# A change to a kernel

A Trainium2 kernel in raw Bass. Each change is traced through the code before it is run; then its result is given, and at the end why.

## The inputs

From the reference program:

~~~python
kernel_name = 'mk_vit_tower_d2_tok_img1024_r4_daf3ff'
~~~

The reference program's inputs, by name, type and shape:

~~~text
x: float32 [32, 3, 96, 96]
L0_tok_ln1_g: float32 [768]
L0_tok_ln1_b: float32 [768]
L0_tok_W_proj: float32 [768, 256]
L0_tok_b_proj: float32 [256]
L0_tok_ln2_g: float32 [256]
L0_tok_ln2_b: float32 [256]
L0_tok_cls_token: float32 [1, 1, 256]
L0_tok_pos_emb: float32 [1, 37, 256]
L0_attn_W_qkv: float32 [1536, 256]
L0_attn_W_proj: float32 [256, 512]
L0_attn_lambda_q1: float32 [16]
L0_attn_lambda_q2: float32 [16]
L0_attn_lambda_k1: float32 [16]
L0_attn_lambda_k2: float32 [16]
L0_ffn_w_gate: float32 [768, 256]
L0_ffn_w_up: float32 [768, 256]
L0_ffn_w_down: float32 [256, 768]
L1_attn_Wq: float32 [256, 256]
L1_attn_Wk: float32 [256, 256]
L1_attn_Wv: float32 [256, 256]
L1_attn_g_scale: float32 []
L1_ffn_Wq: float32 [256, 256]
L1_ffn_routers: float32 [255, 256]
L1_ffn_leaf_keys: float32 [256, 256]
L1_ffn_leaf_values: float32 [256, 256]
L1_ffn_Wout_w: float32 [256, 256]
L1_ffn_Wout_b: float32 [256]
~~~

## The kernel

This version passes the check below. Parts that the changes do not touch are left out, as marked.

~~~python
from contextlib import ExitStack
import math
import numpy as np
import concourse.bass as bass
from concourse import mybir
F32 = mybir.dt.float32
I16 = mybir.dt.int16
U16 = mybir.dt.uint16
ALU = mybir.AluOpType
ACT = mybir.ActivationFunctionType
AX = mybir.AxisListType
P = 128
IMGS = 32
PATCH = 36
TOK = PATCH + 1
NT = IMGS * TOK
CH = 4
CI = IMGS // CH
CT = CI * TOK
CP = CI * PATCH
PAIRS = CI // 2
ED = 256
ET = ED // P
PD = 768
PT6 = PD // P
HEADS = 16
# ... lines 27 to 30 left out
GAP = 64
PW = GAP + TOK
# ... lines 33 to 37 left out
C_ID, C_BD, C_MASK, C_COS, C_SIN, C_END = 0, 128, 256, 264, 301, 338
V_G1, V_B1, V_BP, V_G2, V_B2, V_CLS, V_WB, V_POS, V_END = 0, 6, 12, 14, 16, 18, 20, 22, 22 + 2 * TOK
def bc(ap, shape):
    return ap.to_broadcast(shape)
# ... lines 42 to 44 left out
        def sb(name, shape, dt=F32):
            return top.enter_context(nc.sbuf_tensor(name, shape, dt))
        K = {}
        K["h"] = sb("h", [P, ET, NT])
        K["xn"] = sb("xn", [P, ET, NT])
# ... lines 50 to 54 left out
        K["w1qk"] = sb("w1qk_sb", [P, ET, 2 * ED])
# ... lines 56 to 60 left out
        K["mask1"] = sb("mask1", [P, HT])
# ... lines 62 to 65 left out
        K["pr"] = sb("pr", [P, 4 * HT * GAP])
        K["vx"] = sb("vx", [P, CI, 2, HT * 32])
# ... lines 68 to 80 left out
def tokenizer(nc, K, xT, wtok, vecs, lams, gsc, cst, wqkT, wvT, wprojT, w_up, w_gate, w_down, w1qkT, w1vT):
    h, cs, vec, ident = K["h"], K["cst"], K["vec"], K["ident"]
    with ExitStack() as st:
        def sb(name, shape, dt=F32):
            return st.enter_context(nc.sbuf_tensor(name, shape, dt))
        def ps(name, shape):
            return st.enter_context(nc.psum_tensor(name, shape, F32))
        def sem(name):
            return st.enter_context(nc.semaphore(name))
# ... lines 90 to 95 left out
        sq = sb("t_sq", [P, PT6, CP])
# ... lines 97 to 108 left out
        raw = sb("raw_w", [P, 3, IT * ED])
# ... lines 110 to 135 left out
        sq_ready = sem("sq_ready")
# ... lines 137 to 216 left out
                def project(c):
                    pe.wait_ge(xc_ready, c + 1)
                    if c >= 2:
                        pe.wait_ge(zr_ready, c - 1)
                    for t in range(ET):
                        for k in range(PT6):
                            last = nc.tensor.matmul(p_z[:, c % 2, t, 0:CP], wg[:, k, t * P:(t + 1) * P],
                                                    xc[:, c % 2, k, :], start=(k == 0), stop=(k == PT6 - 1))
                    last.then_inc(z_ready, 1)
# ... lines 226 to 296 left out
                def square(c):
                    act.wait_ge(xc_ready, c + 1)
                    if c >= 1:
                        act.wait_ge(qs_half, c)
                    nc.scalar.activation(sq[:], xc[:, c % 2], ACT.Square).then_inc(sq_ready, 1)
# ... lines 302 to 431 left out
                nc.vector.tensor_scalar(K["mask1"][:], cs[:, C_MASK:C_MASK + HT], K["neglam"][:, 1:2], None, ALU.mult)
# ... lines 433 to 462 left out
def layernorm(nc, K, name, nth):
    h, xn = K["h"], K["xn"]
    with ExitStack() as st:
        def sb(n, shape, dt=F32):
            return st.enter_context(nc.sbuf_tensor(f"{name}_{n}", shape, dt))
        xc = sb("xc", [P, CH, ET, CT])
        sq = sb("sq", [P, CH, ET, CT])
# ... lines 470 to 511 left out
def diff_attention(nc, K):
    h, xn, cs, ident = K["h"], K["xn"], K["cst"], K["ident"]
    NU = ET * PAIRS
    BW = HT * TOK
    with ExitStack() as st:
        def sb(n, shape, dt=F32):
            return st.enter_context(nc.sbuf_tensor(f"da_{n}", shape, dt))
        def ps(n, shape):
            return st.enter_context(nc.psum_tensor(f"da_{n}", shape, F32))
        def sem(n):
            return st.enter_context(nc.semaphore(f"da_{n}"))
        xg, vx = K["xg"], K["vx"]
        pr = K["pr"][:].rearrange("p (s a b) -> p s a b", s=4, b=GAP)
# ... lines 525 to 528 left out
        kx = sb("kx", [P, ET, 2, CI, HT, TOK])
        vt = sb("vt", [P, PAIRS, 512])
        ex = sb("ex", [P, 4, 2 * HT, TOK])
        pts = sb("pts", [P, 2, 4 * PW])
        ot = sb("ot", [P, 4, CT])
        mx = sb("mx", [P, 2, 2 * HT])
        sm = sb("sm", [P, 2, 2 * HT])
        rc = sb("rc", [P, 4, 2 * HT])
        p_s = ps("p_s", [P, 2, 2, 512])
        p_t = ps("p_t", [P, 512])
        p_o = ps("p_o", [P, 512])
        p_v = ps("p_v", [P, 2, 512])
        xg_ready = sem("xg_ready")
        qk_ready = sem("qk_ready")
        rot_ready = sem("rot_ready")
        rot_used = sem("rot_used")
        kx_dve = sem("kx_dve")
        kx_act = sem("kx_act")
        v_ready = sem("v_ready")
        vt_ready = sem("vt_ready")
        vx_ready = sem("vx_ready")
        s_ready = sem("s_ready")
        max_ready = sem("max_ready")
        sub_ready = sem("sub_ready")
        exp_ready = sem("exp_ready")
        sum_ready = sem("sum_ready")
        inv_ready = sem("inv_ready")
        rc_ready = sem("rc_ready")
        norm_ready = sem("norm_ready")
        p_ready = sem("p_ready")
        pt_ready = sem("pt_ready")
        pts_ready = sem("pts_ready")
        pv_ready = sem("pv_ready")
        ot_ready = sem("ot_ready")
        y_ready = sem("y_ready")
        h_done = sem("h_done")
        JOBS = [("k", 0), ("q", 0), ("k", 1), ("q", 1)]
        def span(c):
            return bass.ds(c * CT, CT)
        with nc.Block() as block:
            @block.gpsimd
            def _(pool):
# ... lines 571 to 581 left out
                def units(c, first=False):
                    for u in range(NU):
                        e = ex[0:PW, u % 4]
                        pool.wait_ge(rc_ready, c * NU + u + 1)
                        nc.gpsimd.tensor_tensor(e, e, bc(rc[0:PW, u % 4].unsqueeze(2), [PW, 2 * HT, TOK]),
                                                ALU.mult).then_inc(norm_ready, 1)
                        pool.wait_ge(norm_ready, c * NU + u + 1)
                        if not first or u >= 4:
                            pool.wait_ge(pt_ready, c * NU + u - 4 + 1 + 1)
                        nc.gpsimd.tensor_tensor(pr[0:PW, u % 4, :, 0:TOK], e[:, 0:HT], e[:, HT:2 * HT],
                                                ALU.add).then_inc(p_ready, 1)
# ... lines 593 to 610 left out
            def _(pe):
                def job(c, j, first=False):
# ... lines 613 to 624 left out
                def values(c, p, first=False):
                    if p == 0:
                        pe.wait_ge(xg_ready, c + 1)
                        if not first:
                            pe.wait_ge(h_done, c)
                    if p >= 2:
                        pe.wait_ge(vt_ready, c * PAIRS + p - 1)
                    for k in range(ET):
                        both = xg[:, k, 2 * p:2 * p + 2, :].rearrange("p a b -> p (a b)")
                        last = nc.tensor.matmul(p_v[0:PW, p % 2, :], both[:, 0:PW], K["wv"][:, k, :],
                                                start=(k == 0), stop=(k == ET - 1))
                    last.then_inc(v_ready, 1)
                def scores(c, u):
# ... lines 638 to 646 left out
                    for m in range(2):
                        img = 2 * p + m
# ... lines 649 to 654 left out
                def turn(c, u):
                    pe.wait_ge(p_ready, c * NU + u + 1 + 1)
                    pe.wait_ge(pts_ready, c * NU + u + 1)
                    for hp in range(4):
                        src = pr[0:PW, u % 4, 2 * hp:2 * hp + 2, :].rearrange("p a b -> p (a b)")
                        last = nc.tensor.transpose(p_t[0:PW, hp * PW:(hp + 1) * PW], src[:, 0:PW], ident[0:PW, 0:PW])
                    last.then_inc(pt_ready, 1)
                def attend(c, u):
# ... lines 663 to 677 left out
                def project(c, t, more=True):
                    if t == 0:
                        pe.wait_ge(ot_ready, c * NU + NU + 1)
                        if more:
                            pe.wait_ge(vt_ready, (c + 2) * PAIRS)
                    for k in range(4):
                        last = nc.tensor.matmul(p_v[:, t, 0:CT], K["wp"][:, k, t * P:(t + 1) * P],
                                                ot[:, k, :], start=(k == 0), stop=(k == 3))
                    if t == ET - 1:
                        last.then_inc(y_ready, 1)
                def steps(c, lo, hi, first=False, more=True):
# ... lines 689 to 713 left out
            def _(act):
                def gather(c):
                    nc.scalar.copy(xg[:, :, :, 0:TOK],
                                   xn[:, :, span(c)].rearrange("p t (a b) -> p t a b", b=TOK)).then_inc(xg_ready, 1)
                def expand(c, t, heads):
                    act.wait_ge(rot_used, c * 8 + 4 * t + 2 + 1)
                    for hh in heads:
                        for half in range(2):
                            last = nc.scalar.activation(
                                kx[:, t, half, :, hh, :], kr[:, t, half].rearrange("p (a b) -> p a b", b=TOK),
                                ACT.Copy, scale=K["mask0"][:, hh:hh + 1])
                        last.then_inc(kx_act, 1)
                def values(c, p):
                    if p == 0:
                        act.wait_ge(vx_ready, c * (PAIRS * 4 * 16) + 1)
                    act.wait_ge(v_ready, c * PAIRS + p + 1)
                    nc.scalar.copy(vt[0:PW, p, :], p_v[0:PW, p % 2, :]).then_inc(vt_ready, 1)
                def steps(c, lo, hi, more=True):
# ... lines 732 to 765 left out
            def _(dve):
# ... lines 767 to 777 left out
                def expand(c, t, heads):
                    dve.wait_ge(rot_used, c * 8 + 4 * t + 2 + 1)
                    for hh in heads:
                        for half in range(2):
                            last = nc.vector.tensor_scalar(
                                kx[:, t, half, :, hh, :], kr[:, t, half].rearrange("p (a b) -> p a b", b=TOK),
                                K["mask0"][:, hh:hh + 1], None, ALU.mult)
                        last.then_inc(kx_dve, 1)
                def steps(c, lo, hi, first=False, more=True):
                    for s in range(lo, hi):
                        if s < NU:
                            dve.wait_ge(s_ready, c * NU + s + 1)
                            sc = p_s[0:PW, s % 2, :, 0:BW].rearrange("p a (b c) -> p a b c", c=TOK)
                            nc.vector.tensor_reduce(mx[0:PW, s % 2].rearrange("p (a b) -> p a b", a=2), sc,
                                                    AX.X, ALU.max).then_inc(max_ready, 1)
                            dve.wait_ge(max_ready, c * NU + s + 1)
                            if not first:
                                dve.wait_ge(p_ready, c * NU + s - 4 + 1 + 1)
                            nc.vector.tensor_tensor(
                                ex[0:PW, s % 4].rearrange("p (a b) c -> p a b c", a=2), sc,
                                bc(mx[0:PW, s % 2].rearrange("p (a b) -> p a b", a=2).unsqueeze(3), [PW, 2, HT, TOK]),
                                ALU.subtract).then_inc(sub_ready, 1)
                        if 1 <= s <= NU:
                            u = s - 1
                            dve.wait_ge(exp_ready, c * NU + u + 1)
                            nc.vector.tensor_reduce(sm[0:PW, u % 2], ex[0:PW, u % 4], AX.X, ALU.add).then_inc(sum_ready, 1)
                            dve.wait_ge(sum_ready, c * NU + u + 1)
                            nc.vector.reciprocal(rc[0:PW, u % 4], sm[0:PW, u % 2]).then_inc(inv_ready, 1)
                            dve.wait_ge(inv_ready, c * NU + u + 1)
                            nc.vector.tensor_scalar(rc[0:PW, u % 4, HT:2 * HT], rc[0:PW, u % 4, HT:2 * HT],
                                                    K["neglam"][0:PW, 0:1], None, ALU.mult).then_inc(rc_ready, 1)
                        if s < 4:
                            expand(c, 1, [s])
                        if s >= NU and more:
                            rotate(c + 1, s - NU)
                        if s == NU + 1 and more:
                            expand(c + 1, 0, range(4))
                def add(c):
                    dve.wait_ge(y_ready, c + 1 + 1)
                    nc.vector.tensor_tensor(h[:, :, span(c)], h[:, :, span(c)], p_v[:, :, 0:CT], ALU.add).then_inc(h_done, 1)
                rotate(0, 0)
                rotate(0, 1)
                expand(0, 0, range(4))
                rotate(0, 2)
                rotate(0, 3)
                steps(0, 0, 4, first=True)
                with dve.Fori(0, CH - 1) as i:
                    steps(i, 4, NU + 4)
                    steps(i + 1, 0, 4)
                    add(i)
                steps(CH - 1, 4, NU + 4, more=False)
                add(CH - 1)
def quantised_ffn(nc, K):
    h, xn, ident = K["h"], K["xn"], K["ident"]
    with ExitStack() as st:
        def sb(n, shape, dt=F32):
            return st.enter_context(nc.sbuf_tensor(f"ff_{n}", shape, dt))
        def sem(n):
            return st.enter_context(nc.semaphore(f"ff_{n}"))
# ... lines 837 to 839 left out
        uq = sb("uq", [P, IT, NT], I16)
        sg = sb("sg", [P, 2, NT])
        sq = sb("sq", [P, 2, NT], U16)
        xq = sb("xq", [P, ET, NT], I16)
        oq = sb("oq", [P, 2, IT, CT], I16)
        of = gate[:].rearrange("p a b -> p (a b)")[:, 0:2 * IT * CT].rearrange("p (s a b) -> p s a b", s=2, b=CT)
        part = sb("part", [P, 4, IT * CH])
        pmax = sb("pmax", [P, 8])
        grow = sb("grow", [1, 8])
        sc = sb("sc", [P, 24])
        onesr = sb("onesr", [1, P])
        p_t = st.enter_context(nc.psum_tensor("ff_t", [P, 512], F32))
# ... lines 852 to 858 stand in the diff
        spread = sem("spread")
        scale = sem("scale")
        xq_int = sem("xq_int")
        x_ready = sem("x_ready")
        gu_ready = sem("gu_ready")
        gu_copied = sem("gu_copied")
        gu_max = sem("gu_max")
        gq_ready = sem("gq_ready")
        uq_ready = sem("uq_ready")
        sg_ready = sem("sg_ready")
        sq_ready = sem("sq_ready")
        act_ready = sem("act_ready")
# ... lines 871 to 878 left out
        h_done = sem("h_done")
# ... lines 880 to 882 left out
        X, INV_X = 0, 1
        GMAX, GATE, INV_G, TO_GATE = 2, 3, 4, 5
# ... lines 885 to 887 left out
        def cols(c):
            return slice(c * CT, (c + 1) * CT)
        with nc.Block() as block:
            @block.tensor
            def _(pe):
                def turn_max(n):
                    c, w = ROUND[n]
                    pe.wait_ge(pm_ready, n + 1)
                    for j in range(w):
                        last = nc.tensor.transpose(p_t[0:1, j * P:(j + 1) * P], pmax[:, c + j:c + j + 1], ident)
# ... lines 898 to 941 left out
            def _(act):
                def keep(m, n):
                    c, o = n // (IT // 2), n % (IT // 2) * 2
                    step = m * GS + n
                    act.wait_ge(gu_ready, step + 1)
                    act.wait_ge(gu_max, step + 1)
                    nc.scalar.copy((gate, up)[m][:, o:o + 2, cols(c)], p_g[:, n % 2, :, 0:CT]).then_inc(gu_copied, 1)
                def sigmoid(o):
# ... lines 950 to 953 left out
                    nc.scalar.activation(sg[:, o % 2], gq[:, o], ACT.Sigmoid,
                                         scale=sc[:, GATE:GATE + 1]).then_inc(sg_ready, 1)
# ... lines 956 to 974 left out
            def _(dve):
                nc.vector.memset(onesr[:], 1.0).then_inc(ones_ready, 1)
                steps = [0]
# ... lines 978 to 1023 left out
                def gate_sigmoid(o):
                    dve.wait_ge(sq_ready, o + 1)
                    nc.vector.tensor_tensor(gate[:, o], gq[:, o], sq[:, o % 2], ALU.mult).then_inc(act_ready, 1)
# ... lines 1027 to 1040 left out
                nc.vector.tensor_reduce(pmax[:, 2:3], part[:, 2, 0:IT], AX.X, ALU.max)
                dve.wait_ge(gu_max, 2 * GS)
                nc.vector.tensor_reduce(pmax[:, 3:4], part[:, 1], AX.X, ALU.max).then_inc(pm_ready, 1)
                row_max(2)
                link(nc.vector.tensor_tensor(one(AUMAX, 2), global_max(2), one(UNIT, 2), ALU.mult))
                link(nc.vector.tensor_scalar(one(ACTS, 2), one(AUMAX, 2), QM, 1e-12, ALU.mult, ALU.max))
                link(nc.vector.reciprocal(one(INV_AU, 2), one(ACTS, 2)))
                link(nc.vector.tensor_tensor(one(TO_ACT, 2), one(INV_AU, 2), one(UNIT, 2), ALU.mult))
                nc.vector.tensor_scalar(gq[:, 0], gate[:, 0], one(TO_ACT), None, ALU.mult).then_inc(aq_first, 1)
                link(nc.vector.tensor_tensor(one(PROD), one(ACTS), one(UPS), ALU.mult))
                for o in range(IT):
# ... lines 1052 to 1056 left out
                    nc.vector.tensor_tensor(up[:, o], gq[:, o], uq[:, o], ALU.mult).then_inc(o_ready, 1)
                    dve.wait_ge(o_ready, o + 1)
                    nc.vector.tensor_reduce(part[:, 3, o:o + 1], up[:, o], AX.X, ALU.max,
                                            apply_absolute_value=True).then_inc(o_max, 1)
                dve.wait_ge(o_max, IT)
                nc.vector.tensor_reduce(pmax[:, 4:5], part[:, 3, 0:IT], AX.X, ALU.max).then_inc(pm_ready, 1)
                row_max(3)
                link(nc.vector.tensor_scalar(one(PMAX), global_max(3), one(PROD), None, ALU.mult))
                link(nc.vector.tensor_scalar(one(OUT), one(PMAX), QM, 1e-12, ALU.mult, ALU.max))
                link(nc.vector.reciprocal(one(INV_O), one(OUT)))
                link(nc.vector.tensor_scalar(one(TO_OUT), one(INV_O), one(PROD), None, ALU.mult))
                for c in range(CH + 1):
                    if c < CH:
                        nc.vector.tensor_scalar(oq[:, c % 2], up[:, :, cols(c)], one(TO_OUT), None,
                                                ALU.mult).then_inc(oq_ready, 1)
                        dve.wait_ge(oq_ready, c + 1)
                        if c >= 2:
                            dve.wait_ge(y_ready, c - 1)
                        nc.vector.tensor_copy(of[:, c % 2], oq[:, c % 2]).then_inc(of_ready, 1)
                    if c >= 1:
                        dve.wait_ge(y_ready, c)
                        if c < CH:
                            dve.wait_ge(of_ready, c + 1)
                        nc.vector.scalar_tensor_tensor(out=h[:, :, cols(c - 1)], in0=p_g[:, (c - 1) % 2, :, 0:CT],
                                                       scalar=one(OUT), in1=h[:, :, cols(c - 1)],
                                                       op0=ALU.mult, op1=ALU.add).then_inc(h_done, 1)
def cosine_attention(nc, K):
# ... lines 1084 to 1089 stand in the diff
        def ps(n, shape):
            return st.enter_context(nc.psum_tensor(f"ca_{n}", shape, F32))
        def sem(n):
# ... lines 1093 to 1098 stand in the diff
        inv = sb("inv", [P, 2, ET, CT])
        qn = sb("qn", [P, ET, CT])
        kn = sb("kn", [P, ET, CT])
        kx = sb("kx", [P, ET, CI, HT, TOK])
        vx = sb("vx", [P, CI, HT, 2, HD])
        vs = sb("vs", [P, PAIRS, HT, 2, HD])
        ex = sb("ex", [P, 4, HEADS, TOK])
        pts = sb("pts", [P, 2, 2, 4 * PW])
        mx = sb("mx", [P, 2, HEADS])
        sm = sb("sm", [P, 2, HEADS])
        rc = sb("rc", [P, 4, HEADS])
        p_s = ps("p_s", [P, 2, 2, 512])
        p_t = ps("p_t", [P, 512])
# ... lines 1112 to 1125 stand in the diff
        vs_ready = sem("vs_ready")
        vx_ready = sem("vx_ready")
        s_ready = sem("s_ready")
        max_ready = sem("max_ready")
        sub_ready = sem("sub_ready")
        exp_ready = sem("exp_ready")
        sum_ready = sem("sum_ready")
        rc_ready = sem("rc_ready")
        p_ready = sem("p_ready")
        pt_ready = sem("pt_ready")
        pts_ready = sem("pts_ready")
        pv_ready = sem("pv_ready")
        h_done = sem("h_done")
        def span(c):
            return bass.ds(c * CT, CT)
        with nc.Block() as block:
            @block.gpsimd
# ... lines 1143 to 1158 stand in the diff
            def _(sp):
                def send(c):
                    for b in range(2):
# ... lines 1162 to 1389 stand in the diff
    NN = LEAVES - 1
    with ExitStack() as st:
        def sb(n, shape, dt=F32):
            return st.enter_context(nc.sbuf_tensor(f"tr_{n}", shape, dt))
        def ps(n, shape):
            return st.enter_context(nc.psum_tensor(f"tr_{n}", shape, F32))
        def sem(n):
            return st.enter_context(nc.semaphore(f"tr_{n}"))
        wq = sb("wq", [P, ET, ED])
        wr = sb("wr", [P, ET, NN])
        lf = sb("lf", [P, ET, LEAVES])
        wo = sb("wo", [P, ET, ED])
        route = sb("route", [P, ET, NN])
        leafo = sb("leafo", [P, ET, ED])
# ... lines 1404 to 1410 left out
        p_t = ps("p_t", [P, 2, 512])
# ... lines 1412 to 1427 left out
        with nc.Block() as block:
            @block.sync
            def _(sp):
                sp.dma_start(wq[:], wq1).then_inc(w_in, 16)
                sp.dma_start(wr[:], routT).then_inc(w_in, 16)
                sp.dma_start(lf[:], leafT).then_inc(w_in, 16)
                sp.dma_start(wo[:], woutT).then_inc(w_in, 16)
                for c in range(CH):
                    sp.wait_ge(y_ready, c + 1)
                    sp.dma_start(outT[:, :, c * CT:(c + 1) * CT], y[:, :, c * CT:(c + 1) * CT]).then_inc(stored, 16)
                sp.wait_ge(stored, CH * 16)
# ... lines 1439 to 1499 left out
            def _(dve):
                done = 0
                for a, b in HALF:
                    dve.wait_ge(sig_ready, b)
                    n = b - a
                    for lv in range(DEPTH):
                        w = 2 ** lv
                        src, dst = (lpb, lpa) if lv % 2 else (lpa, lpb)
                        pair = dst[:, a:b, 0:2 * w].rearrange("p n (c s) -> p n c s", s=2)
# ... lines 1509 to 1529 left out
def constants():
# ... lines 1531 to 1535 left out
    inv = (np.float32(1.0) / np.float32(10000.0) ** (np.arange(0, 2 * HD, 2, dtype=np.float32) / np.float32(2 * HD)))
# ... lines 1537 to 1576 left out
~~~

## The check

Each version is built for the chip and then run in the instruction-level simulator with its race detector on. The run must end, and the outputs must be finite and agree with the reference within bounds. A version can fail by a data race, a semaphore race, a deadlock, NaN or inf, wrong values, a read of memory that it has not written, or a refusal by the build. The simulator fills memory that was never written with NaN and refuses most reads of bytes that still belong to an earlier tile.

## Change 1, to the kernel above

~~~diff
--- before.py
+++ after.py
@@ -852,7 +852,6 @@
         p_b = st.enter_context(nc.psum_tensor("ff_b", [P, 512], F32))
         p_g = st.enter_context(nc.psum_tensor("ff_g", [P, 2, 2, 512], F32))
         ones_ready = sem("ones_ready")
-        xmax = sem("xmax")
         pm_ready = sem("pm_ready")
         turned = sem("turned")
         row_ready = sem("row_ready")
@@ -1084,6 +1083,8 @@
     h, xn, cs, ident = K["h"], K["xn"], K["cst"], K["ident"]
     NU = PAIRS
     BW = HT * TOK
+    HI = CI // 2
+    HC = HI * TOK
     with ExitStack() as st:
         def sb(n, shape, dt=F32):
             return st.enter_context(nc.sbuf_tensor(f"ca_{n}", shape, dt))
@@ -1093,6 +1094,7 @@
             return st.enter_context(nc.semaphore(f"ca_{n}"))
         xg = K["xg"]
         pr = K["pr"][:].rearrange("p (s a b) -> p s a b", s=2, b=GAP)
+        raw = sb("raw", [P, 2, ET, CT])
         sq = sb("sq", [P, 2, ET, CT])
         ss = sb("ss", [P, 2, ET, CT])
         ls = sb("ls", [P, 2, ET, CT])
@@ -1112,14 +1114,17 @@
         p_o = ps("p_o", [P, 512])
         p_x = ps("p_x", [P, 2, 512])
         init = sem("init")
+        gap_zero = sem("gap_zero")
         xg_ready = sem("xg_ready")
         qk_ready = sem("qk_ready")
+        raw_kept = sem("raw_kept")
         sq_ready = sem("sq_ready")
         ss_ready = sem("ss_ready")
         ss_kept = sem("ss_kept")
         log_ready = sem("log_ready")
         inv_ready = sem("inv_ready")
-        qk_normed = sem("qk_normed")
+        kn_ready = sem("kn_ready")
+        qn_ready = sem("qn_ready")
         kx_dve = sem("kx_dve")
         kx_act = sem("kx_act")
         v_ready = sem("v_ready")
@@ -1143,16 +1148,16 @@
             def _(pool):
                 nc.gpsimd.memset(vx[:], 0.0).then_inc(init, 1)
                 nc.gpsimd.memset(vs[:], 0.0).then_inc(init, 1)
-                for counter in (sub_ready, pv_ready, h_done, pts_ready, pt_ready, p_ready, vx_ready):
-                    pool.sem_inc(counter, 1)
-                def units(c):
-                    for u in range(NU):
-                        pool.wait_ge(rc_ready, c * NU + u + 1)
-                        pool.wait_ge(pt_ready, (c * NU + max(u - 1, 0)) * 2 + 1)
-                        nc.gpsimd.tensor_tensor(pr[0:PW, u % 2, :, 0:TOK], ex[0:PW, u % 4],
-                                                bc(rc[0:PW, u % 4].unsqueeze(2), [PW, HEADS, TOK]),
+                def units(c, first=False):
+                    for s in range(NU):
+                        u = c * NU + s
+                        pool.wait_ge(rc_ready, u + 1)
+                        if not first or s >= 2:
+                            pool.wait_ge(pt_ready, (u - 2) * 2 + 2)
+                        nc.gpsimd.tensor_tensor(pr[0:PW, s % 2, :, 0:TOK], ex[0:PW, s % 4],
+                                                bc(rc[0:PW, s % 4].unsqueeze(2), [PW, HEADS, TOK]),
                                                 ALU.mult).then_inc(p_ready, 1)
-                units(0)
+                units(0, first=True)
                 with pool.Fori(1, CH) as i:
                     units(i)
             @block.sync
@@ -1162,228 +1167,307 @@
                         sp.wait_ge(vs_ready, c * 2 + b + 1)
                         sp.dma_start(vx[GAP:GAP + TOK, 4 * b:4 * b + 4:2], vs[0:TOK, 2 * b:2 * b + 2]).then_inc(vx_ready, 16)
                         sp.dma_start(vx[0:TOK, 4 * b + 1:4 * b + 4:2], vs[GAP:GAP + TOK, 2 * b:2 * b + 2]).then_inc(vx_ready, 16)
-                sp.wait_ge(init, 2)
                 send(0)
                 with sp.Fori(1, CH) as i:
                     send(i)
             @block.tensor
             def _(pe):
-                def job(c, j):
-                    pe.wait_ge(sub_ready, c * NU + 1)
-                    for t in range(ET):
-                        o = (1 - j) * ED + t * P
-                        for k in range(ET):
-                            last = nc.tensor.matmul(p_s[:, j, t, 0:CT], K["w1qk"][:, k, o:o + P],
-                                                    xn[:, k, span(c)], start=(k == 0), stop=(k == ET - 1))
+                def project(n, j, t, first=False):
+                    bank = t if j == 0 else 1 - t
+                    if j == 1:
+                        pe.wait_ge(ss_kept, n * 4 + t + 1)
+                    elif t == 0:
+                        if not first:
+                            pe.wait_ge(ss_kept, n * 4)
+                    elif not first:
+                        pe.wait_ge(vs_ready, (n - 1) * 2)
+                    o = (1 - j) * ED + t * P
+                    for k in range(ET):
+                        last = nc.tensor.matmul(p_x[:, bank, 0:CT], K["w1qk"][:, k, o:o + P],
+                                                xn[:, k, span(n)], start=(k == 0), stop=(k == ET - 1))
                     last.then_inc(qk_ready, 1)
-                def squares(c, j, first=False):
-                    pe.wait_ge(sq_ready, c * 2 + j + 1)
-                    if j:
-                        pe.wait_ge(ss_kept, c * 2 + 1)
-                    elif not first:
-                        pe.wait_ge(vs_ready, c * 2)
-                    for t in range(ET):
-                        last = nc.tensor.matmul(p_x[:, t, 0:CT], cs[:, C_BD:C_BD + P], sq[:, j, t],
-                                                start=True, stop=True)
-                    last.then_inc(ss_ready, 1)
-                def values(c):
-                    pe.wait_ge(xg_ready, c + 1)
-                    pe.wait_ge(ss_kept, c * 2 + 2)
-                    for p in range(PAIRS):
+                def squares(n, j, t, first=False):
+                    pe.wait_ge(sq_ready, n * 4 + 2 * j + t + 1)
+                    if j == 0 and t == 0:
+                        pe.wait_ge(raw_kept, n * 4 + 2)
+                    if j == 0 and t == 1 and not first:
+                        pe.wait_ge(vs_ready, (n - 1) * 2 + 1)
+                    nc.tensor.matmul(p_x[:, 1 - t, 0:CT], cs[:, C_BD:C_BD + P], sq[:, j, t],
+                                     start=True, stop=True).then_inc(ss_ready, 1)
+                def values(c, b, more):
+                    if b == 0:
+                        pe.wait_ge(xg_ready, c + 1)
+                        if more:
+                            pe.wait_ge(raw_kept, (c + 1) * 4 + 1)
+                    elif more:
+                        pe.wait_ge(ss_kept, (c + 1) * 4 + 3)
+                    if not more:
+                        pe.wait_ge(ss_kept, (c + 1) * 4)
+                    for q in range(2):
+                        p = 2 * b + q
                         for k in range(ET):
                             both = xg[:, k, 2 * p:2 * p + 2, :].rearrange("p a b -> p (a b)")
-                            last = nc.tensor.matmul(p_x[0:PW, p // 2, (p % 2) * ED:(p % 2 + 1) * ED], both[:, 0:PW],
+                            last = nc.tensor.matmul(p_x[0:PW, b, q * ED:(q + 1) * ED], both[:, 0:PW],
                                                     K["w1v"][:, k, :], start=(k == 0), stop=(k == ET - 1))
                     last.then_inc(v_ready, 1)
-                def scores(c, u):
-                    if u < 2:
-                        pe.wait_ge(qk_normed, c * 2 + 2)
-                    else:
-                        pe.wait_ge(sub_ready, c * NU + u - 1 + 1)
-                    if u == 0:
-                        pe.wait_ge(kx_dve, c + 1)
-                        pe.wait_ge(kx_act, c + 1)
+                def scores(c, s, first):
+                    if not first or s >= 2:
+                        pe.wait_ge(sub_ready, c * NU + s - 1)
+                    if s % 2 == 0:
+                        for ready in (kx_dve, kx_act, qn_ready):
+                            pe.wait_ge(ready, c * 2 + s // 2 + 1)
                     for m in range(2):
-                        img = 2 * u + m
+                        img = 2 * s + m
                         for t in range(ET):
-                            last = nc.tensor.matmul(p_s[GAP * m:GAP * m + TOK, u % 2, t, 0:BW],
+                            last = nc.tensor.matmul(p_s[GAP * m:GAP * m + TOK, s % 2, t, 0:BW],
                                                     qn[:, t, img * TOK:(img + 1) * TOK],
                                                     kx[:, t, img].rearrange("p a b -> p (a b)"), start=True, stop=True)
                     last.then_inc(s_ready, 1)
-                def turn(c, u, b):
+                def turn(c, s, b, first):
+                    u = c * NU + s
                     if b == 0:
-                        pe.wait_ge(p_ready, c * NU + u + 1 + 1)
-                    pe.wait_ge(pts_ready, (c * NU + u) * 2 + b + 1)
+                        pe.wait_ge(p_ready, u + 1)
+                    if not first or s or b:
+                        pe.wait_ge(pts_ready, u * 2 + b)
                     for hq in range(4):
-                        src = pr[0:PW, u % 2, 8 * b + 2 * hq:8 * b + 2 * hq + 2, :].rearrange("p a b -> p (a b)")
+                        src = pr[0:PW, s % 2, 8 * b + 2 * hq:8 * b + 2 * hq + 2, :].rearrange("p a b -> p (a b)")
                         last = nc.tensor.transpose(p_t[0:PW, hq * PW:(hq + 1) * PW], src[:, 0:PW], ident[0:PW, 0:PW])
                     last.then_inc(pt_ready, 1)
-                def attend(c, u):
-                    if u == 0:
-                        pe.wait_ge(vx_ready, (c + 1) * 64 + 1)
-                    pe.wait_ge(pts_ready, (c * NU + u) * 2 + 2 + 1)
-                    pe.wait_ge(h_done, c * NU + u + 1)
+                def attend(c, s, first):
+                    pair = s % NU
+                    u = c * NU + s
+                    if pair % 2 == 0:
+                        pe.wait_ge(vx_ready, (c if s >= 0 else c - 1) * 64 + 32 * (pair // 2) + 32)
+                    pe.wait_ge(pts_ready, u * 2 + 2)
+                    if not first or s:
+                        pe.wait_ge(h_done, u)
                     for m in range(2):
                         for hp in range(HT):
                             col = (hp // 4) * 2 * TOK + m * TOK
                             last = nc.tensor.matmul(
                                 p_o[32 * (hp % 4):32 * (hp % 4) + 32, col:col + TOK],
-                                vx[0:PW, 2 * u + m, hp].rearrange("p a b -> p (a b)"),
-                                pts[0:PW, u % 2, hp // 4, (hp % 4) * PW + GAP * m:(hp % 4) * PW + GAP * m + TOK],
+                                vx[0:PW, 2 * pair + m, hp].rearrange("p a b -> p (a b)"),
+                                pts[0:PW, pair % 2, hp // 4, (hp % 4) * PW + GAP * m:(hp % 4) * PW + GAP * m + TOK],
                                 start=True, stop=True)
                     last.then_inc(pv_ready, 1)
-                def units(c, more):
-                    for s in range(NU + 3):
+                def steps(c, first=False, more=True):
+                    for s in range(NU if more else NU + 3):
                         if s < NU:
-                            scores(c, s)
-                        elif more and s < NU + 2:
-                            job(c + 1, s - NU)
-                        if 2 <= s < NU + 2:
-                            turn(c, s - 2, 0)
-                        if more and s > NU:
-                            squares(c + 1, s - NU - 1)
-                        if s >= 3:
-                            attend(c, s - 3)
-                        if 2 <= s < NU + 2:
-                            turn(c, s - 2, 1)
-                    if more:
-                        values(c + 1)
-                pe.wait_ge(init, 2)
+                            scores(c, s, first)
+                        turns = (not first or s >= 2) and s - 2 < NU
+                        if more and s == 0:
+                            project(c + 1, 0, 0)
+                        if turns:
+                            turn(c, s - 2, 0, first)
+                        if more:
+                            if s == 0:
+                                if first:
+                                    pe.wait_ge(ss_kept, 4)
+                                    project(c + 1, 0, 1, first=True)
+                                else:
+                                    project(c + 1, 0, 1)
+                            if s == 1:
+                                squares(c + 1, 0, 0)
+                                squares(c + 1, 0, 1)
+                            if s == 2:
+                                squares(c + 1, 1, 0)
+                                squares(c + 1, 1, 1)
+                        if not first or s >= 3:
+                            attend(c, s - 3, first)
+                        if turns:
+                            turn(c, s - 2, 1, first)
+                        if s == 0:
+                            values(c, 0, more)
+                        if more and s == 1:
+                            project(c + 1, 1, 0)
+                            project(c + 1, 1, 1)
+                        if s == 3:
+                            values(c, 1, more)
                 for j in range(2):
-                    job(0, j)
-                for j in range(2):
-                    squares(0, j, first=True)
-                values(0)
-                with pe.Fori(0, CH - 1) as i:
-                    units(i, True)
-                units(CH - 1, False)
+                    for t in range(ET):
+                        project(0, j, t, first=True)
+                    for t in range(ET):
+                        squares(0, j, t, first=True)
+                pe.wait_ge(gap_zero, 1)
+                steps(0, first=True)
+                with pe.Fori(1, CH - 1) as i:
+                    steps(i)
+                steps(CH - 1, more=False)
             @block.scalar
             def _(act):
-                def gather(c):
+                def gather(c, first=False):
+                    if not first:
+                        act.wait_ge(v_ready, c * 2)
                     nc.scalar.copy(xg[:, :, :, 0:TOK],
                                    xn[:, :, span(c)].rearrange("p t (a b) -> p t a b", b=TOK)).then_inc(xg_ready, 1)
-                def square(c, j):
-                    act.wait_ge(qk_ready, c * 2 + j + 1)
-                    nc.scalar.activation(sq[:, j], p_s[:, j, :, 0:CT], ACT.Square).then_inc(sq_ready, 1)
-                def inverse(c, j):
-                    act.wait_ge(ss_kept, c * 2 + j + 1)
+                def square(n, j, t):
+                    act.wait_ge(raw_kept, n * 4 + 2 * j + t + 1)
+                    nc.scalar.activation(sq[:, j, t], raw[:, j, t], ACT.Square).then_inc(sq_ready, 1)
+                def inverse(n, j):
+                    act.wait_ge(ss_kept, n * 4 + 2 * j + 2)
                     nc.scalar.activation(ls[:, j], ss[:, j], ACT.Ln, scale=L2_SCALE).then_inc(log_ready, 1)
-                    act.wait_ge(log_ready, c * 2 + j + 1)
+                    act.wait_ge(log_ready, n * 2 + j + 1)
                     nc.scalar.activation(inv[:, j], ls[:, j], ACT.Exp, scale=-0.5,
                                          bias=K["eps"][:, 1:2]).then_inc(inv_ready, 1)
-                def expand(c):
-                    act.wait_ge(qk_normed, c * 2 + 1)
+                def expand(n, half, first=False):
+                    act.wait_ge(kn_ready, n + 1)
+                    if not first:
+                        act.wait_ge(s_ready, n * NU + 2 * half - 2)
                     for t in range(ET):
                         for hh in range(5, HT):
-                            last = nc.scalar.activation(kx[:, t, :, hh, :], kn[:, t].rearrange("p (a b) -> p a b", b=TOK),
-                                                        ACT.Copy, scale=K["mask1"][:, hh:hh + 1])
+                            last = nc.scalar.activation(
+                                kx[:, t, half * HI:(half + 1) * HI, hh, :],
+                                kn[:, t, half * HC:(half + 1) * HC].rearrange("p (a b) -> p a b", b=TOK),
+                                ACT.Copy, scale=K["mask1"][:, hh:hh + 1])
                     last.then_inc(kx_act, 1)
-                def values(c, b):
+                def values(c, b, first=False):
+                    act.wait_ge(v_ready, c * 2 + b + 1)
+                    if not first:
+                        act.wait_ge(pv_ready, (c - 1) * NU + 2 * b + 2)
+                    if not first or b:
+                        act.wait_ge(vx_ready, c * 64 + b * 32)
                     v = p_x[:, b].rearrange("p (q a b c) -> p q a b c", q=2, a=2, c=HD)
                     im = slice(4 * b, 4 * b + 4, 2)
                     im1 = slice(4 * b + 1, 4 * b + 4, 2)
                     pp = slice(2 * b, 2 * b + 2)
+                    nc.scalar.copy(vs[0:TOK, pp, :, 1, :], v[0:TOK, :, 1])
+                    nc.scalar.copy(vs[GAP:PW, pp, :, 0, :], v[GAP:PW, :, 0])
                     nc.scalar.copy(vx[0:TOK, im, :, 0, :], v[0:TOK, :, 0])
-                    nc.scalar.copy(vs[0:TOK, pp, :, 1, :], v[0:TOK, :, 1])
-                    nc.scalar.copy(vx[GAP:PW, im1, :, 1, :], v[GAP:PW, :, 1])
-                    nc.scalar.copy(vs[GAP:PW, pp, :, 0, :], v[GAP:PW, :, 0]).then_inc(vs_ready, 1)
-                def units(c, more):
-                    for s in range(NU + 2):
+                    nc.scalar.copy(vx[GAP:PW, im1, :, 1, :], v[GAP:PW, :, 1]).then_inc(vs_ready, 1)
+                def steps(c, first=False, more=True):
+                    for s in range(NU if more else NU + 2):
+                        u = c * NU + s
+                        if s == 0 and not first:
+                            gather(c)
                         if s < NU:
-                            act.wait_ge(sub_ready, c * NU + s + 1 + 1)
-                            nc.scalar.activation(ex[0:PW, s % 4], ex[0:PW, s % 4], ACT.Exp).then_inc(exp_ready, 1)
-                        elif more:
-                            square(c + 1, s - NU)
+                            act.wait_ge(sub_ready, u + 1)
+                            nc.scalar.activation(ex[0:PW, s], ex[0:PW, s], ACT.Exp).then_inc(exp_ready, 1)
                         if s == 0:
-                            act.wait_ge(v_ready, c + 1)
-                            act.wait_ge(vx_ready, c * 64 + 1)
-                            act.wait_ge(pv_ready, c * NU + 1)
-                        if s < 2:
-                            values(c, s)
+                            expand(c, 1, first)
+                        if more and s == 0:
+                            square(c + 1, 0, 0)
+                            square(c + 1, 0, 1)
+                        for b in range(2):
+                            if not first or s >= 2:
+                                act.wait_ge(pt_ready, (u - 2) * 2 + b + 1)
+                                nc.scalar.copy(pts[0:PW, s % 2, b], p_t[0:PW, 0:4 * PW]).then_inc(pts_ready, 1)
+                            if more and b == 0:
+                                if s == 1:
+                                    inverse(c + 1, 0)
+                                if s == 2:
+                                    inverse(c + 1, 1)
                         if more and s == 1:
-                            gather(c + 1)
-                        if s >= 2:
-                            u = s - 2
-                            for b in range(2):
-                                act.wait_ge(pt_ready, (c * NU + u) * 2 + b + 1 + 1)
-                                nc.scalar.copy(pts[0:PW, u % 2, b], p_t[0:PW, 0:4 * PW]).then_inc(pts_ready, 1)
-                    if more:
-                        for j in range(2):
-                            inverse(c + 1, j)
-                        expand(c + 1)
+                            square(c + 1, 1, 0)
+                            square(c + 1, 1, 1)
+                        if s == 0:
+                            values(c, 0, first)
+                        if more and s == 3:
+                            expand(c + 1, 0)
+                        if s == 3:
+                            values(c, 1, first)
+                gather(0, first=True)
                 act.wait_ge(init, 2)
-                gather(0)
                 for j in range(2):
-                    square(0, j)
-                for j in range(2):
+                    for t in range(ET):
+                        square(0, j, t)
                     inverse(0, j)
-                expand(0)
-                with act.Fori(0, CH - 1) as i:
-                    units(i, True)
-                units(CH - 1, False)
+                expand(0, 0, first=True)
+                steps(0, first=True)
+                with act.Fori(1, CH - 1) as i:
+                    steps(i)
+                steps(CH - 1, more=False)
             @block.vector
             def _(dve):
-                def keep(c, j):
-                    dve.wait_ge(ss_ready, c * 2 + j + 1)
-                    nc.vector.tensor_scalar(ss[:, j], p_x[:, :, 0:CT], 1e-24, None, ALU.max).then_inc(ss_kept, 1)
-                def normalise(c, j):
-                    dve.wait_ge(inv_ready, c * 2 + j + 1)
-                    nc.vector.tensor_tensor((kn, qn)[j][:], p_s[:, j, :, 0:CT], inv[:, j], ALU.mult).then_inc(qk_normed, 1)
-                def expand(c):
-                    dve.wait_ge(qk_normed, c * 2 + 1)
+                def keep_raw(n, j, first=False):
+                    for t in range(ET):
+                        dve.wait_ge(qk_ready, n * 4 + 2 * j + t + 1)
+                        if t == 0 and not first:
+                            dve.wait_ge(qn_ready if j else kn_ready, n * 2 if j else n)
+                        nc.vector.tensor_copy(raw[:, j, t], p_x[:, 1 - t if j else t, 0:CT]).then_inc(raw_kept, 1)
+                def keep_sums(n, j):
+                    for t in range(ET):
+                        dve.wait_ge(ss_ready, n * 4 + 2 * j + t + 1)
+                        nc.vector.tensor_scalar(ss[:, j, t], p_x[:, 1 - t, 0:CT], 1e-24, None, ALU.max).then_inc(ss_kept, 1)
+                def normalise_keys(n, first=False):
+                    dve.wait_ge(inv_ready, n * 2 + 1)
+                    if not first:
+                        dve.wait_ge(kx_dve, n * 2)
+                        dve.wait_ge(kx_act, n * 2)
+                    nc.vector.tensor_tensor(kn[:], raw[:, 0], inv[:, 0], ALU.mult).then_inc(kn_ready, 1)
+                def normalise_queries(n, half, first=False):
+                    if half == 0:
+                        dve.wait_ge(inv_ready, n * 2 + 2)
+                    if not first:
+                        dve.wait_ge(s_ready, n * NU + 2 * half - 2)
+                    part = slice(half * HC, (half + 1) * HC)
+                    nc.vector.tensor_tensor(qn[:, :, part], raw[:, 1, :, part], inv[:, 1, :, part],
+                                            ALU.mult).then_inc(qn_ready, 1)
+                def expand(n, half, first=False):
+                    dve.wait_ge(kn_ready, n + 1)
+                    if not first:
+                        dve.wait_ge(s_ready, n * NU + 2 * half - 2)
                     for t in range(ET):
                         for hh in range(5):
                             last = nc.vector.tensor_scalar(
-                                kx[:, t, :, hh, :], kn[:, t].rearrange("p (a b) -> p a b", b=TOK),
+                                kx[:, t, half * HI:(half + 1) * HI, hh, :],
+                                kn[:, t, half * HC:(half + 1) * HC].rearrange("p (a b) -> p a b", b=TOK),
                                 K["mask1"][:, hh:hh + 1], None, ALU.mult)
                     last.then_inc(kx_dve, 1)
-                def add(c, u):
-                    dve.wait_ge(pv_ready, c * NU + u + 1 + 1)
-                    pair = bass.ds(c * CT + u * 2 * TOK, 2 * TOK)
+                def add(c, s):
+                    dve.wait_ge(pv_ready, c * NU + s + 1)
+                    pair = bass.ds(c * CT + s * 2 * TOK, 2 * TOK)
                     nc.vector.tensor_tensor(h[:, :, pair], h[:, :, pair],
                                             p_o[:, 0:4 * TOK].rearrange("p (a b) -> p a b", a=2),
                                             ALU.add).then_inc(h_done, 1)
-                def units(c, more):
-                    for s in range(NU + 1):
-                        if s >= 4:
-                            add(c, s - 4)
+                def steps(c, first=False, more=True):
+                    for s in range(NU if more else NU + 4):
+                        u = c * NU + s
                         if s < NU:
-                            dve.wait_ge(s_ready, c * NU + s + 1)
+                            dve.wait_ge(s_ready, u + 1)
                             sc = p_s[0:PW, s % 2, :, 0:BW].rearrange("p a (b c) -> p a b c", c=TOK)
                             nc.vector.tensor_reduce(mx[0:PW, s % 2].rearrange("p (a b) -> p a b", a=2), sc,
                                                     AX.X, ALU.max).then_inc(max_ready, 1)
-                            dve.wait_ge(max_ready, c * NU + s + 1)
-                            dve.wait_ge(p_ready, c * NU + 1)
+                            dve.wait_ge(max_ready, u + 1)
+                            if not first:
+                                dve.wait_ge(p_ready, u - 3)
                             nc.vector.tensor_tensor(
-                                ex[0:PW, s % 4].rearrange("p (a b) c -> p a b c", a=2), sc,
+                                ex[0:PW, s].rearrange("p (a b) c -> p a b c", a=2), sc,
                                 bc(mx[0:PW, s % 2].rearrange("p (a b) -> p a b", a=2).unsqueeze(3), [PW, 2, HT, TOK]),
                                 ALU.subtract).then_inc(sub_ready, 1)
-                        if s >= 1:
-                            u = s - 1
-                            dve.wait_ge(exp_ready, c * NU + u + 1)
-                            nc.vector.tensor_reduce(sm[0:PW, u % 2], ex[0:PW, u % 4], AX.X, ALU.add).then_inc(sum_ready, 1)
-                            dve.wait_ge(sum_ready, c * NU + u + 1)
-                            nc.vector.reciprocal(rc[0:PW, u % 4], sm[0:PW, u % 2]).then_inc(rc_ready, 1)
-                    add(c, 1)
-                    if more:
-                        keep(c + 1, 0)
-                        add(c, 2)
-                        keep(c + 1, 1)
-                        normalise(c + 1, 0)
-                        add(c, 3)
-                        expand(c + 1)
-                        normalise(c + 1, 1)
-                    else:
-                        add(c, 2)
-                        add(c, 3)
-                for j in range(2):
-                    keep(0, j)
-                normalise(0, 0)
-                expand(0)
-                normalise(0, 1)
-                with dve.Fori(0, CH - 1) as i:
-                    units(i, True)
-                units(CH - 1, False)
+                        if not first:
+                            add(c, s - 4)
+                        if (not first or s >= 1) and s <= NU:
+                            dve.wait_ge(exp_ready, u)
+                            nc.vector.tensor_reduce(sm[0:PW, (s - 1) % 2], ex[0:PW, (s - 1) % 4], AX.X,
+                                                    ALU.add).then_inc(sum_ready, 1)
+                            dve.wait_ge(sum_ready, u)
+                            nc.vector.reciprocal(rc[0:PW, (s - 1) % 4], sm[0:PW, (s - 1) % 2]).then_inc(rc_ready, 1)
+                        if more and s == 0:
+                            keep_raw(c + 1, 0)
+                        if s == 0:
+                            normalise_queries(c, 1, first)
+                            expand(c, 1, first)
+                        if more and s == 1:
+                            keep_sums(c + 1, 0)
+                            keep_raw(c + 1, 1)
+                        if more and s == 2:
+                            normalise_keys(c + 1)
+                            keep_sums(c + 1, 1)
+                        if more and s == 3:
+                            normalise_queries(c + 1, 0)
+                            expand(c + 1, 0)
+                nc.vector.memset(p_s[32:64], 0.0).then_inc(gap_zero, 1)
+                keep_raw(0, 0, first=True)
+                keep_sums(0, 0)
+                keep_raw(0, 1, first=True)
+                normalise_keys(0, first=True)
+                keep_sums(0, 1)
+                expand(0, 0, first=True)
+                normalise_queries(0, 0, first=True)
+                steps(0, first=True)
+                with dve.Fori(1, CH - 1) as i:
+                    steps(i)
+                steps(CH - 1, more=False)
 def tree_ffn(nc, K, wq1, routT, leafT, woutT, outT):
     h, xn, vec, ident = K["h"], K["xn"], K["vec"], K["ident"]
     NTT = (NT + P - 1) // P
~~~

### Trace

1. Hunks, in order.
- Feed-forward: the semaphore `xmax` is no longer allocated.
- Cosine attention constants: `HI = 4`, `HC = 148`.
- New SBUF tensor `raw [P,2,ET,CT]`; new semaphores `gap_zero`, `raw_kept`, `kn_ready`, `qn_ready`; `qk_normed` goes.
- Pool: the seven `sem_inc` presets go; the waits of `units` are renumbered.
- Sync: `sp.wait_ge(init, 2)` goes.
- PE: projections and sums of squares both use the two `p_x` banks; `p_s` holds scores only; `turn` and `attend` run across chunk boundaries.
- ACT: squares come from `raw`; `expand` works by halves; `values` reorders its copies.
- DVE: memset of `p_s[32:64]`, `keep_raw`, `keep_sums`, split normalise/expand, and `add` four steps late.

2. `xmax`: no printed line uses it. Lines 978 to 1023 are left out, so a use there cannot be excluded.

3. Space. `raw` adds 2*2*296*4 = 4736 bytes per partition. The phase's main tensors come to about 75 KiB. The feed-forward phase holds `gate`, `up`, `gq`, `uq` and `sg`, whose sizes depend on the unprinted `IT`; with IT = 4 they alone pass 80 KiB. The peak is probably elsewhere. PSUM is unchanged.

4. Are the gap rows of `p_s` written before being read? DVE reads `p_s[0:PW]`, rows 0..100, while scores write rows 0..36 and 64..100. The old `job` filled rows 37..63; now `memset(p_s[32:64], 0.0)` does, in fp32, over both slots and both t. PE waits `gap_zero` before its first scores, and DVE's first read waits `s_ready`, so memset, PE and DVE are chained. The Trainium skill's PSUM page says inactive partitions of a written quadrant keep their data, so the zeros survive. Gap rows then give max 0, exp 1, sum 37: finite.

5. `p_x` prologue, n=0. `project(0,0,t)` fills banks 0 and 1. `squares(0,0,0)` writes bank 1 after `raw_kept` 2. `squares(0,0,1)` writes bank 0, already copied. `project(0,1,0)` writes bank 1 after `ss_kept` 1, and `project(0,1,1)` bank 0 after 2. DVE reads `1 - t if j else t`, which parses as (1-t) for j=1 and t for j=0, matching PE. `squares(0,1,t)` waits `sq_ready` 3 and 4, which imply `raw_kept` 3 and 4.

6. `p_x` in a chunk, c=1, n=2.
- s=0: `project(2,0,0)` takes bank 0 after `ss_kept` 8. `project(2,0,1)` takes bank 1 after `vs_ready` 2, so `values(0,1)` has been evacuated. `values(1,0)` takes bank 0 after `raw_kept` 9.
- s=1: `squares(2,0,0)` takes bank 1 after `raw_kept` 10; `squares(2,0,1)` bank 0 after `vs_ready` 3. The key sums are read before the query projections, by `ss_kept` 9 and 10.
- s=3: `values(1,1)` takes bank 1 after `ss_kept` 11, the read of `squares(2,1,0)`.

At c=0 the special branch waits `ss_kept` 4 before bank 1. At c=3 both value groups wait 16, the final total. No access overlaps.

7. `raw` reuse. `keep_raw(n,0)` waits `kn_ready` n and `keep_raw(n,1)` waits `qn_ready` 2n, so both query halves have been consumed. ACT's squares of the old contents precede the `inv_ready` on which the normalises waited. `inv` is rewritten only after later `ss_kept` counts, which follow the readers on DVE's queue. `kn` is rewritten after `kx_dve` and `kx_act` reach 2n.

8. `kx`/`qn` halves. Half 1 of chunk c waits `s_ready` 4c, after scores 3 of c-1. Half 0 of c+1 waits 4c+2, after scores 1 of c. Scores at s=0 wait counts 2c+1, at s=2 2c+2. Images 0..3 lie in half 0 and 4..7 in half 1.

9. Can `vx_ready >= 64c+32` be met by the wrong DMAs? Each b posts 32 from two DMAs, and the Trainium skill's DMA page warns that partial increments of two DMAs can fill a count. ACT's `values(c,1)` waits `c * 64 + 32` before giving `vs_ready` 2c+2, on which sync issues b=1; `values(c,0)` for c ≥ 1 waits 64c. Therefore b=1 cannot start before b=0 has landed. The same waits free `vs`. `vx` is freed by `pv_ready` (c-1)*4+2b+2, exactly the pairs of that half.

10. Removed `init` waits: sync starts after `vs_ready`, which ACT gives after `act.wait_ge(init, 2)`; PE reads `vx` after `vx_ready`. Both inherit the order.

11. Presets removed. Waits by unit u: scores `sub_ready` u-1 frees slot u-2. The subtract's `p_ready` u-3 frees `ex` unit u-4. Pool's `pt_ready` 2(u-2)+2 frees `pr` unit u-2. Attend's `h_done` u frees `p_o`. `turn` waits `pts_ready` 2u+b. No stale +1 remains. Negative s: s=-3 gives pair 1, slot 1, u=4c-3, all consistent.

12. `pts` has no `pv_ready` wait on ACT. Its slot for unit u-2 was read by attend u-4. PE issues attend u-4 one step before turn u-2, and the TensorE page states matmuls complete in program order. `pt_ready` therefore covers that read.

13. Deadlock, c=1.
- s=0: PE scores 4, project, turn 2 b0, project, then attend 1 needs `h_done` 1. DVE gives that after subtract 4, since attend 0 ran at s=3 before. Turn b1 needs ACT's b0 copy, behind squares that need `raw_kept` 10; both projections are already issued. `values(1,0)` on ACT needs `pv_ready` 2, from attend 1 before PE's `values`.
- s=1: ACT's `inverse(2,0)` needs `ss_kept` 10, whose squares PE issues before attend. DVE then waits for `project(2,1,*)`, blocked only by turn b1, which needs ACT's b0 copy, before the inverse.
- s=2: `inverse(2,1)` needs `ss_kept` 12; its squares follow turn b0 and precede attend. DVE's `normalise_keys` needs `inv_ready` 5, issued at ACT s=1.
- s=3: `expand(2,0)` needs `kn_ready` 3, from s=2. `values(1,1)` needs `pv_ready` 4, from attend at s=2.

No cycle.

14. Ends. First chunk: turns begin at s=2, attend at s=3, and ACT copies at s=2, matching. Last chunk: PE runs s=0..6 (turn 3 at 5, attend 3 at 6), ACT to 5, DVE to 7 (adds -4..3). All 16 adds occur once.

15. Weighing. Banks, slots, counts and queue order close. The riskiest new access is the sharing of two `p_x` banks by projections, sums and values; `pe.wait_ge(ss_kept, (c + 1) * 4 + 3)` together with the other `ss_kept` waits and the `raw_kept`, `sq_ready` and `vs_ready` waits closes it. What remains is unprinted use of `xmax`. The forecast is a pass.

Verdict before the run: it passes the check (chance of passing: 88 in 100).

### Result

The version passed the check.

## Why change 1 passed

A near version read memory that it had not written, or went out of bounds:

~~~text
RuntimeError: Attempt to read data for psum tensor ca_p_s (id: 19) accessed memory that's potentially conflicting with
  - ln_b_mu (line 472, 
~~~

From that version to this one:

~~~diff
--- before.py
+++ after.py
@@ -853,5 +853,4 @@
         p_g = st.enter_context(nc.psum_tensor("ff_g", [P, 2, 2, 512], F32))
         ones_ready = sem("ones_ready")
-        xmax = sem("xmax")
         pm_ready = sem("pm_ready")
         turned = sem("turned")
@@ -1116,4 +1115,5 @@
         p_x = ps("p_x", [P, 2, 512])
         init = sem("init")
+        gap_zero = sem("gap_zero")
         xg_ready = sem("xg_ready")
         qk_ready = sem("qk_ready")
@@ -1289,4 +1289,5 @@
                     for t in range(ET):
                         squares(0, j, t, first=True)
+                pe.wait_ge(gap_zero, 1)
                 steps(0, first=True)
                 with pe.Fori(1, CH - 1) as i:
@@ -1456,4 +1457,5 @@
                             normalise_queries(c + 1, 0)
                             expand(c + 1, 0)
+                nc.vector.memset(p_s[32:64], 0.0).then_inc(gap_zero, 1)
                 keep_raw(0, 0, first=True)
                 keep_sums(0, 0)
~~~

The easiest place to break was the gap rows of `p_s`. Scores write `p_s[GAP * m:GAP * m + TOK, ...]`, which is rows 0 to 36 and 64 to 100, but DVE reduces `p_s[0:PW, ...]`, rows 0 to 100. Rows 37 to 63 were once filled by `job`, which projected into all 128 rows of `p_s`. The change moves projections to `p_x`, so nothing else writes those rows.

`nc.vector.memset(p_s[32:64], 0.0).then_inc(gap_zero, 1)` fills them across both slots and both `t`. `pe.wait_ge(gap_zero, 1)` puts it before the first scores, and DVE's reads wait on `s_ready`. Scores later overwrite only rows 32 to 36 of that range, so the zeros last through every chunk.

The near version lacks the memset and its semaphore. Its message names a read of `ca_p_s` that meets bytes of `ln_b_mu`, a layernorm tensor. The likely reader is the max `tensor_reduce` of the first unit; the cut message does not name the instruction. The near version also allocates `xmax`, which has no bearing on PSUM.

The deciding rule, that the simulator refuses most reads of bytes that still belong to an earlier tile, comes from the check's description and the message. The PSUM page supports the zeros lasting: a matmul leaves data on inactive partitions of a written quadrant untouched.

On a chip. No chip run of this version is shown, and a pass in the simulator leaves that open.

The trace in hindsight. The forecast was right. Step 4 decided it: it names the rows, the new writer and the order. The near run confirms that the memset is needed, while the rows and the order follow from the code.

Step 3 is false: "with IT = 4 they alone pass 80 KiB". `gate` and `up`, whose declarations are unprinted, take 18944 bytes each in fp32, `uq` and `sg` 9472 each; with `gq` at 9472 or 18944 (its dtype is unprinted too) the sum is 66304 or 75776 bytes, under 81920.

Step 13 is false: "blocked only by turn b1". `project(2,1,*)` also waits `ss_kept` 9 and 10, and the attend before it waits `h_done` 2. DVE issues the `add` and `keep_sums` first, so no cycle follows.

Step 2 rested on left-out lines and step 3 guessed the peak; the pass settles `xmax` and the space. Step 15 ranked `p_x` as riskiest, while the near run failed on `p_s`.

To carry over. When a change moves a full-height matmul out of a PSUM tensor whose other writers leave partition gaps, check who now writes the gap rows that a spanning read still covers, and that this write is ordered before the first read.
